# A change to a kernel

A Trainium2 kernel in Tile. Each change is traced through the code before it is run; then its result is given, and at the end why.

## The inputs

The reference program's inputs, by name, type and shape:

~~~text
x: float32 [12500, 64]
src: int32 [212500]
dst: int32 [212500]
edge_attr_64: float32 [212500, 64]
edge_weight1: float32 [212500, 1]
L0_gnn_conv1_Wl: float32 [64, 64]
L0_gnn_conv1_bl: float32 [64]
L0_gnn_conv1_Wr: float32 [64, 64]
L0_gnn_mlp_W1: float32 [64, 64]
L0_gnn_mlp_b1: float32 [64]
L0_gnn_mlp_W2: float32 [64, 64]
L0_gnn_mlp_b2: float32 [64]
L0_gnn_conv2_Wl: float32 [64, 64]
L0_gnn_conv2_bl: float32 [64]
L0_gnn_conv2_Wr: float32 [64, 64]
L1_gnn_u: float32 [16, 64]
L1_gnn_W1: float32 [128, 64]
L1_gnn_b1: float32 [64]
L1_gnn_g1: float32 [64]
L1_gnn_be1: float32 [64]
L1_gnn_W2: float32 [128, 64]
L1_gnn_b2: float32 [64]
L1_gnn_g2: float32 [64]
L1_gnn_be2: float32 [64]
L2_gnn_weight: float32 [64, 64]
L2_gnn_h_bias: float32 [64]
L3_gnn_W: float32 [64, 64]
L3_gnn_b: float32 [64]
~~~

## The kernel

This version passes the check below. Parts that the changes do not touch are left out, as marked.

~~~python
from contextlib import ExitStack
import concourse.bass as bass
import concourse.tile as tile
from concourse import mybir
from concourse._compat import with_exitstack
from concourse.masks import make_identity
F32 = mybir.dt.float32
I32 = mybir.dt.int32
BF16 = mybir.dt.bfloat16
F16 = mybir.dt.float16
AF = mybir.ActivationFunctionType
ALU = mybir.AluOpType
AX = mybir.AxisListType
ET = mybir.EngineType
PSUM = bass.MemoryType.PSUM
P = 128
F = 64
T3 = 3 * F
D = 4
G0 = 480
BIG = 4.0e6
J = 8
CH = P * J
W = 128
EPS = 1e-5
MARGIN = 64
# ... lines 27 to 29 left out
IN_RANGE = "a node index, a flag, or the number of windows between two node indices"
def edge_groups(n_edges):
    out, e = [], 0
    while e < n_edges or len(out) % J:
        n = min(2 * P, n_edges - e)
        assert n % 2 == 0
        out += [(e, n // 2), (e + n // 2, n // 2)]
        e += n
    return out
def static_windows(n_nodes, n_edges):
    last = -(-n_nodes // P) * P - 1
    out = []
    for e, n in edge_groups(n_edges):
        lo = e * n_nodes // n_edges - MARGIN
        hi = (e + n) * n_nodes // n_edges + MARGIN
        lo, hi = min(max(lo, 0), last), min(max(hi, 0), last)
        if n < P:
            hi = last
        out.append((lo // P, hi // P - lo // P + 1))
    return out
class Net:
    def __init__(self, tc, aps, n_edges):
        self.tc, self.nc = tc, tc.nc
        self.x, self.src, self.dst, self.att, self.ea, self.wts, self.wbd, self.cols, self.rows, self.wins, self.edst, self.esrc, self.out = aps
        self.E = n_edges
        self.N = self.x.shape[0]
        self.NB = -(-self.N // P)
        self.NP = self.NB * P
        self.NG = self.src.shape[1]
        self.NCH = self.NG // J
        self.full = self.N // P
        self.tail = self.N - self.full * P
    def constants(self, const):
        nc = self.nc
        NG = self.NG
        self.srci = const.tile([P, NG], I32, name="srci")
        nc.sync.dma_start(self.srci, self.src)
        self.wt = const.tile([F, 11, F], F32, name="wt")
        nc.sync.dma_start(self.wt, self.wts)
        self.wb = const.tile([P, P], F32, name="wb")
        nc.scalar.dma_start(self.wb, self.wbd)
        self.col = const.tile([P, 8], F32, name="col")
        nc.sync.dma_start(self.col, self.cols)
        self.row = const.tile([P, 4, F], F32, name="row")
        nc.scalar.dma_start(self.row, self.rows)
        self.ident = const.tile([P, P], F32, name="ident")
        make_identity(nc, self.ident)
        self.i64 = self.ident[0:F, 0:F]
        self.identb = const.tile([P, P], BF16, name="identb")
        nc.vector.tensor_copy(self.identb, self.ident)
        self.bad = const.tile([P, 4], F32, name="bad")
        nc.vector.memset(self.bad, 0.0)
        iota_i = const.tile([P, 4 * P], I32, name="iota_i")
        nc.gpsimd.iota(iota_i, pattern=[[1, 4 * P]], base=0, channel_multiplier=0)
        self.iota = const.tile([P, 3 * P], F32, name="iota")
        nc.vector.tensor_copy(self.iota, iota_i[:, 0 : 3 * P])
        self.ramp = {}
        for n in (2, 3):
            w = -(-n * P // 6) * 2
            ramp = const.tile([P, 3, w + 2], F16, name=f"ramp{n}")
            for r in range(3):
                nc.vector.tensor_copy(ramp[:, r, 0:w], iota_i[:, r * w : (r + 1) * w])
            self.ramp[n] = ramp[:, :, 0:w]
        self.line = const.tile([P, 4 * P], F16, name="line")
        nc.vector.tensor_copy(self.line, iota_i)
        self.drel = const.tile([P, NG], F32, name="drel")
        self.epst = const.tile([P, 1], F32, name="epst")
        nc.vector.memset(self.epst, EPS)
        self.w1 = const.tile([P, F], F32, name="w1")
        self.w2 = const.tile([P, F], F32, name="w2")
# ... lines 100 to 102 left out
        self.wlr2 = const.tile([F, 2 * F], F32, name="wlr2")
        nc.vector.tensor_copy(self.wlr2, self.wt[:, WL2 : WR2 + 1, :].rearrange("p a f -> p (a f)"))
    def check_windows(self, prep):
        nc = self.nc
        NG = self.NG
        dsti = prep.tile([P, NG], I32, name="dsti")
        nc.scalar.dma_start(dsti, self.dst)
        wn = prep.tile([P, 2, NG], F32, name="wn")
        nc.sync.dma_start(wn, self.wins)
        nc.vector.tensor_copy(self.drel, dsti)
        nc.vector.tensor_tensor(self.drel, self.drel, wn[:, 0, :], ALU.subtract)
        over = prep.tile([P, NG], F32, name="over")
        nc.vector.tensor_tensor(over, self.drel, wn[:, 1, :], ALU.is_ge)
        under = prep.tile([P, NG], F32, name="under")
        nc.vector.tensor_single_scalar(under, self.drel, 0.0, ALU.is_lt)
        nc.vector.tensor_tensor(over, over, under, ALU.max)
        nc.vector.tensor_reduce(self.bad[:, 0:1], over, AX.X, ALU.max)
    def verdict(self, pool, psum):
        nc = self.nc
        part = pool.tile([P, 1], F32, name="part")
        nc.vector.tensor_reduce(part, self.bad, AX.X, ALU.max)
        pt = psum.tile([1, P], F32, name="pt")
        nc.tensor.transpose(pt[0:1, :], part, self.ident)
        worst = pool.tile([1, 1], F32, name="worst")
        nc.vector.tensor_reduce(worst, pt[0:1, :], AX.X, ALU.max)
        badi = pool.tile([1, 1], I32, name="badi")
        nc.vector.tensor_single_scalar(badi, worst, 0.0, ALU.is_gt)
        return self.nc.values_load(
            badi[0:1, 0:1], min_val=0, max_val=1, skip_runtime_bounds_check_because=IN_RANGE
        )
    def row_bias(self, r, nb):
        return self.row[:, r, :][:, None, :].to_broadcast([P, nb, F])
    def affine(self, scale, bias, mean, var, gamma, beta):
        nc = self.nc
        nc.scalar.activation(scale, var, AF.Sqrt, bias=self.epst[0 : scale.shape[0], :])
        nc.vector.reciprocal(scale, scale)
        nc.vector.tensor_tensor(scale, scale, gamma, ALU.mult)
        nc.vector.tensor_tensor(bias, mean, scale, ALU.mult)
        nc.vector.tensor_tensor(bias, beta, bias, ALU.subtract)
    def edge_bn(self, pool, stats, n_stats):
        nc = self.nc
        col = self.col
        mv = pool.tile([P, 2], F32, name="mvh")
        nc.vector.bn_aggr(mv, stats[:, 0:n_stats, :].rearrange("p a b -> p (a b)"))
        mo = pool.tile([P, 2], F32, name="mo")
        nc.sync.dma_start(mo[0:F, :], mv[F:P, :])
        nc.scalar.dma_start(mo[F:P, :], mv[0:F, :])
        half = pool.tile([P, 3], F32, name="half")
        nc.vector.tensor_tensor(half[:, 0:2], mv, mo, ALU.add)
        nc.vector.tensor_single_scalar(half[:, 0:2], half[:, 0:2], 0.5, ALU.mult)
        nc.vector.tensor_tensor(half[:, 2:3], mv[:, 0:1], half[:, 0:1], ALU.subtract)
        nc.vector.tensor_tensor(half[:, 2:3], half[:, 2:3], half[:, 2:3], ALU.mult)
        nc.vector.tensor_tensor(half[:, 1:2], half[:, 1:2], half[:, 2:3], ALU.add)
        sb = pool.tile([P, 2], F32, name="sb")
        self.affine(sb[:, 0:1], sb[:, 1:2], half[:, 0:1], half[:, 1:2], col[:, G1 : G1 + 1], col[:, BE1 : BE1 + 1])
        return sb
    def tail_stats(self, stats, n_stats, h):
        for q in range(J // 2):
            n = edge_groups(self.E)[(self.NCH - 1) * J + 2 * q][1]
            if n:
                self.nc.vector.bn_stats(stats[:, n_stats, :], h[:, q * P : q * P + n])
                n_stats += 1
        return n_stats
def together(main, n_main, side, n_side, start=0):
    made = 0
    for i, _ in enumerate(main):
        want = n_side * max(0, i + 1 - start) // max(1, n_main - start)
        while made < want and next(side, None) is None:
            made += 1
    for _ in side:
        pass
@with_exitstack
def fast(ctx: ExitStack, net: Net):
    tc, nc = net.tc, net.nc
    N, NB, NP, NG, NCH, E = net.N, net.NB, net.NP, net.NG, net.NCH, net.E
    wt, col, ident, i64, row = net.wt, net.col, net.ident, net.i64, net.row
    wins = static_windows(N, E)
    bmax = max(b0 + n - 1 for b0, n in wins[:G0])
    dmin = min(b0 for b0, _ in wins[G0:])
    HB = NB // 2
    assert NB % 2 == 0 and G0 % J == 0 and dmin <= bmax + 1
    keep = ctx.enter_context(tc.tile_pool(name="keep", bufs=1))
    psum = ctx.enter_context(tc.tile_pool(name="psum", bufs=1, space=PSUM))
    dram = ctx.enter_context(tc.tile_pool(name="dram", bufs=1, space=bass.MemoryType.DRAM))
    node = ctx.enter_context(tc.tile_pool(name="node", bufs=3))
    X = keep.tile([P, NB, F], F32, name="X")
# ... lines 189 to 193 left out
    rdeg = keep.tile([P, NB], F32, name="rdeg")
    dinv = keep.tile([P, NB], F32, name="dinv")
    dinv2 = keep.tile([P, NB], F32, name="dinv2")
    t_adj = dram.tile([NB - dmin, P, NB * P], BF16, name="t_adj")
    def split(parts, t, rest):
        hi, mid, lo = parts
        nc.scalar.copy(hi, t)
        nc.vector.tensor_tensor(rest, t, hi, ALU.subtract)
        nc.scalar.copy(mid, rest)
        nc.vector.tensor_tensor(lo, rest, mid, ALU.subtract)
    def thirds(t):
        return [t[..., i * F : (i + 1) * F] for i in range(3)]
    def gather_pass(work, n_groups, message, done, m=T3, close=None, closed=()):
        first, last = {}, {}
        for g, (b0, n) in enumerate(wins[:n_groups]):
            for b in range(b0, b0 + n):
                first.setdefault(b, g)
                last[b] = g
        ps = {}
        msg = None
        for g, (b0, n) in enumerate(wins[:n_groups]):
            c, j = divmod(g, J)
            if j == 0:
                msg = message(c)
            oh = work.tile([P, 3 * P + 6], BF16, name="oh", bufs=8)
            ramp = net.ramp[max(n, 2)]
            nc.vector.tensor_scalar(
                oh[:, 0 : 3 * ramp.shape[2]], ramp, net.drel[:, g : g + 1], None, ALU.is_equal
            )
            for b in range(b0, b0 + n):
                if first[b] == g:
                    ps[b] = psum.tile([P, T3 + 1], F32, name="ps", tag="agg", bufs=3)
                nc.tensor.matmul(
                    ps[b][:, 0:m], oh[:, (b - b0) * P : (b - b0 + 1) * P], msg[:, j, 0:m],
                    start=first[b] == g, stop=last[b] == g and b not in closed,
                )
            for b in range(b0, b0 + n):
                if last[b] == g:
                    if b in closed:
                        close(b, ps[b], False)
                    done(b, ps.pop(b))
            if j == J - 1:
                yield
    def hybrid_pass(work, adj, t, xs, done, loops):
        def close(b, ps, start):
            left = (NB if b >= dmin else 0) + (1 if loops else 0)
            for h in range(2 if b >= dmin else 0):
                at = adj.tile([P, HB, P], BF16, name="at")
# ... lines 242 to 244 left out
                for s in range(HB):
                    left -= 1
                    nc.tensor.matmul(ps[:, 0:T3], at[:, s, :], xs[:, h * HB + s, :], start=start, stop=left == 0)
                    start = False
            if loops:
                nc.tensor.matmul(ps[:, 0:T3], net.identb, xs[:, b, :], start=start, stop=True)
        def dense():
            for b in range(bmax + 1, NB):
                ps = psum.tile([P, T3], F32, name="pd", tag="blk", bufs=2)
                close(b, ps, True)
                done(b, ps)
                yield
        closed = range(0 if loops else dmin, NB)
        sums = gather_pass(work, G0, gathered(work, t), done, close=close, closed=closed)
        together(sums, G0 // J, dense(), NB - 1 - bmax)
    def summed(ps):
        r = node.tile([P, F], F32, name="sum3")
        nc.vector.tensor_reduce(r, ps[:, 0:T3].rearrange("p (t f) -> p f t", t=3), AX.X, ALU.add)
        return r
    def rows_of(table, out, g):
        nc.gpsimd.indirect_dma_start(
            out=out,
            out_offset=None,
            in_=table,
            in_offset=bass.IndirectOffsetOnAxis(ap=net.srci[:, g : g + 1], axis=0),
        )
    def gathered(work, table, m=T3, dtype=BF16):
        def message(c):
            msg = work.tile([P, J, m], dtype, name="msg", tag=f"msg{m}", bufs=4)
            for j in range(J):
                rows_of(table, msg[:, j, :], c * J + j)
            return msg
        return message
    def split_messages(work, t):
        msg = work.tile([P, J, T3], BF16, name="parts", bufs=4)
        rest = work.tile([P, J, F], F32, name="rest", bufs=2)
        split(thirds(msg), t, rest)
        return msg
    def table(name, m=T3, dtype=BF16):
        return dram.tile([NP, m], dtype, name=name)
    def to_table(t, xs, b, r):
        rest = node.tile([P, F], F32, name="nrest")
        split(thirds(xs[:, b, :]), r, rest)
        nc.sync.dma_start(t[b * P : (b + 1) * P, :], xs[:, b, :])
    def layernorm(b):
        st = node.tile([P, 6], F32, name="st")
        mv = node.tile([P, 2], F32, name="mv")
        nc.vector.bn_stats(st, X[:, b, :])
        nc.vector.bn_aggr(mv, st)
        sd = node.tile([P, 1], F32, name="sd")
        nc.scalar.activation(sd, mv[:, 1:2], AF.Sqrt, bias=net.epst)
        nc.vector.reciprocal(sd, sd)
        shift = node.tile([P, 1], F32, name="shift")
        nc.vector.scalar_tensor_tensor(shift, mv[:, 0:1], -1.0, sd, ALU.mult, ALU.mult)
        nc.scalar.activation(X[:, b, :], X[:, b, :], AF.Identity, bias=shift, scale=sd)
    def transposed(t):
        m = t.shape[1]
        pt = psum.tile([P, P], F32, name="pxt", tag="a")
        nc.tensor.transpose(pt[0:m, :], t, ident)
        xt = node.tile([P, P], F32, name="xt")
        nc.scalar.copy(xt[0:m, :], pt[0:m, :])
        return xt[0:m, :]
    def times(b, weight):
        xt = transposed(X[:, b, :])
        pr = psum.tile([P, F], F32, name="pr", tag="c", bufs=2)
        nc.tensor.matmul(pr, xt, weight, start=True, stop=True)
        return pr
    def mean_and_own(b, ps):
        cat = node.tile([P, 2 * F], F32, name="cat")
        nc.scalar.activation(cat[:, 0:F], summed(ps), AF.Copy, scale=rdeg[:, b : b + 1])
        nc.scalar.copy(cat[:, F : 2 * F], X[:, b, :])
        return transposed(cat)
    LQ = 125
    LC = E // LQ
    RW = N // LQ // D
    assert LQ * LC == E and LQ * RW * D == N
    KEYS = NB * D
    W0 = dmin * P // D
    n_win = N // D
    def adjacency(kl):
        key = kl.tile([P, n_win], F32, name="key")
        low = kl.tile([P, n_win], F16, name="low")
        t_keys = dram.tile([2 * E + 2 * P], F32, name="t_keys")
        starts = kl.tile([P, RW], I32, name="starts")
        with tc.tile_pool(name="prep", bufs=1) as prep:
            d = prep.tile([LQ, LC + 1], I32, name="d")
            nc.scalar.dma_start(d, bass.AP(tensor=net.edst.tensor, offset=net.edst.offset, ap=[[LC, LQ], [1, LC + 1]]))
            s = prep.tile([LQ, LC], I32, name="s")
            nc.scalar.dma_start(s, net.esrc.rearrange("(q c) -> q c", c=LC))
            df = prep.tile([LQ, LC + 1], F32, name="df")
            nc.vector.tensor_copy(df, d)
            base = prep.tile([LQ, 1], I32, name="base")
            nc.gpsimd.iota(base, pattern=[[0, 1]], base=RW * D, channel_multiplier=-RW * D)
            basef = prep.tile([LQ, 1], F32, name="basef")
            nc.vector.tensor_copy(basef, base)
            rel = prep.tile([LQ, LC], F16, name="rel")
            nc.vector.tensor_scalar(rel, df[:, 0:LC], basef, None, ALU.add)
            yield
            tmp = prep.tile([LQ, LC], I32, name="tmp")
            nc.vector.tensor_tensor(tmp, df[:, 0:LC], df[:, 1 : LC + 1], ALU.is_gt)
            nc.vector.tensor_reduce(net.bad[0:LQ, 1:2], tmp, AX.X, ALU.max)
            yield
            less = prep.tile([LQ, 3 * RW + 1], F32, name="less")
            junk = prep.tile([LQ, LC], F16, name="junk")
            for k in range(3 * RW + 1):
                nc.vector.tensor_scalar(
                    junk, rel, float(D * k), None, ALU.is_lt, ALU.add, accum_out=less[:, k : k + 1]
                )
                if k % 4 == 3:
                    yield
            off = prep.tile([LQ, 1], F32, name="off")
            nc.vector.tensor_scalar(off, less[:, 3 * RW : 3 * RW + 1], float(LC), None, ALU.is_lt)
            nc.vector.tensor_tensor(net.bad[0:LQ, 2:3], less[:, 0:1], off, ALU.max)
            shifts = prep.tile([P, P + 2], F32, name="shifts")
            nc.vector.memset(shifts, 0.0)
            nc.vector.tensor_copy(shifts[:, 1 : P + 1], ident)
            pst = psum.tile([P, RW + 1], F32, name="pst", tag="a")
# ... lines 362 to 366 left out
            before = prep.tile([LQ, 1], I32, name="before")
            nc.gpsimd.iota(before, pattern=[[0, 1]], base=-LC, channel_multiplier=LC)
            beforef = prep.tile([LQ, 1], F32, name="beforef")
            nc.vector.tensor_copy(beforef, before)
            nc.vector.tensor_single_scalar(beforef, beforef, 0.0, ALU.max)
            st = prep.tile([LQ, RW + 1], F32, name="sts")
            nc.vector.tensor_scalar(st, pst[0:LQ, :], beforef, float(E), ALU.add, ALU.min)
            held = prep.tile([LQ, RW], F32, name="held")
            nc.vector.tensor_tensor(held, st[:, 1 : RW + 1], st[:, 0:RW], ALU.subtract)
            nc.vector.tensor_single_scalar(held, held, float(P), ALU.is_gt)
            nc.vector.tensor_reduce(net.bad[0:LQ, 3:4], held, AX.X, ALU.max)
            nc.vector.tensor_single_scalar(starts[0:LQ, :], st[:, 0:RW], 2.0, ALU.mult)
            yield
            kf = prep.tile([LQ, LC], F32, name="kf")
            pairs = prep.tile([LQ, LC, 2], F32, name="pairs")
            nc.vector.tensor_single_scalar(tmp, d[:, 0:LC], D.bit_length() - 1, ALU.arith_shift_right)
            nc.vector.tensor_single_scalar(kf, tmp, float(KEYS), ALU.mult)
            nc.vector.tensor_single_scalar(tmp, d[:, 0:LC], D - 1, ALU.bitwise_and)
            nc.vector.tensor_tensor(kf, kf, tmp, ALU.add)
            yield
            nc.vector.tensor_single_scalar(tmp, s, P.bit_length() - 1, ALU.arith_shift_right)
            nc.vector.scalar_tensor_tensor(kf, tmp, float(D), kf, ALU.mult, ALU.add)
            nc.vector.tensor_single_scalar(tmp, s, P - 1, ALU.bitwise_and)
            nc.vector.tensor_copy(pairs[:, :, 1], tmp)
            yield
            nc.gpsimd.iota(tmp, pattern=[[1, LC]], base=0, channel_multiplier=LC)
            nc.vector.tensor_scalar(df[:, 0:LC], tmp, float(G0 * P), BIG, ALU.is_lt, ALU.mult)
            nc.vector.tensor_tensor(pairs[:, :, 0], kf, df[:, 0:LC], ALU.add)
            nc.scalar.dma_start(t_keys[0 : 2 * E].rearrange("(q c) -> q c", c=2 * LC), pairs.rearrange("q c t -> q (c t)"))
            none = prep.tile([1, 2 * P], F32, name="none")
# ... lines 397 to 400 left out
        with tc.tile_pool(name="rows", bufs=1) as rows:
            first = rows.tile([LQ, RW], I32, name="first")
            nc.gpsimd.iota(first, pattern=[[KEYS, RW]], base=0, channel_multiplier=KEYS * RW)
            firstf = rows.tile([LQ, RW], F32, name="firstf")
            nc.vector.tensor_copy(firstf, first)
            edges = rows.tile([LQ, RW, P, 2], F32, name="edges")
            for r in range(RW):
                nc.gpsimd.indirect_dma_start(
                    out=edges[:, r, :, :].rearrange("q c t -> q (c t)"),
                    out_offset=None,
                    in_=t_keys.rearrange("(a b) -> a b", b=1),
                    in_offset=bass.IndirectOffsetOnAxis(ap=starts[0:LQ, r : r + 1], axis=0),
# ... lines 413 to 415 left out
            for r in range(RW):
                here = edges[:, r, :, 0]
                nc.vector.tensor_scalar(here, here, firstf[:, r : r + 1], None, ALU.subtract)
                pe = psum.tile([P, 2, P], F32, name="ped", tag="a")
                for i in range(2):
# ... lines 421 to 423 left out
                if r % 5 == 4:
                    yield
        yield "ready"
        with tc.tile_pool(name="build", bufs=1) as build:
            for b in range(dmin, NB):
                w0, w1 = b * P // D, min((b + 1) * P // D, n_win)
                a = build.tile([P, NB, P], BF16, name="a", bufs=2)
                if w1 < (b + 1) * P // D:
                    nc.vector.memset(a[:, :, (w1 - w0) * D : P], 0.0)
                for w in range(w0, w1):
                    i = (w - w0) % J
                    if i == 0:
                        n = min(J, w1 - w)
                        lows = build.tile([P, J, P], BF16, name="lows", bufs=3)
                        nc.vector.tensor_tensor(
                            lows[:, 0:n, :],
                            net.line[:, 0:P][:, None, :].to_broadcast([P, n, P]),
                            low[:, w : w + n][:, :, None].to_broadcast([P, n, P]),
                            ALU.is_equal,
                        )
                    keys = build.tile([P, KEYS], BF16, name="keys", bufs=4)
                    nc.vector.tensor_scalar(keys, net.line[:, 0:KEYS], key[:, w : w + 1], None, ALU.is_equal)
                    pb = psum.tile([P, KEYS], F32, name="pb", tag="blk", bufs=2)
                    nc.tensor.matmul(pb, lows[:, i, :], keys, start=True, stop=True)
# ... lines 448 to 454 left out
    def conv1(b, ps):
        nc.vector.tensor_single_scalar(rdeg[:, b : b + 1], ps[:, T3 : T3 + 1], 1.0, ALU.max)
        nc.vector.reciprocal(rdeg[:, b : b + 1], rdeg[:, b : b + 1])
        nc.vector.tensor_single_scalar(dinv2[:, b : b + 1], ps[:, T3 : T3 + 1], 1.0, ALU.add)
        h = mean_and_own(b, ps)
        for weight, bias, func in ((net.w1, BL1, AF.Relu), (wt[:, M1, :], BM1, AF.Relu), (wt[:, M2, :], BM2, AF.Identity)):
            p1 = psum.tile([F, P], F32, name="p1", tag="c", bufs=2)
            nc.tensor.matmul(p1, weight, h, start=True, stop=True)
            h = node.tile([F, P], F32, name="h1")
            nc.scalar.activation(h, p1, func, bias=col[0:F, bias : bias + 1])
        pr = psum.tile([P, 2 * F], F32, name="pr2", tag="c", bufs=2)
        nc.tensor.matmul(pr, h, net.wlr2, start=True, stop=True)
        to_table(t_h, xs, b, pr[:, 0:F])
        nc.vector.tensor_tensor(X[:, b, :], X[:, b, :], pr[:, F : 2 * F], ALU.add)
        nc.vector.tensor_tensor(X[:, b, :], X[:, b, :], row[:, RL2, :], ALU.add)
    t_x = table("t_x", T3 + 2)
    t_h = table("t_h")
    with tc.tile_pool(name="xs0", bufs=1) as xp:
        xs = xp.tile([P, NB, T3], BF16, name="xs")
        with tc.tile_pool(name="work0", bufs=1) as work, tc.tile_pool(name="kl", bufs=1) as kl:
            with tc.tile_pool(name="wins", bufs=1) as prep:
                net.check_windows(prep)
                XC = J
                for b0 in range(0, NB, XC):
                    nb = min(XC, NB - b0)
                    parts = prep.tile([P, XC, T3 + 2], BF16, name="xparts", bufs=2)
                    rest = prep.tile([P, XC, F], F32, name="xrest", bufs=2)
                    split(thirds(parts[:, 0:nb, :]), X[:, b0 : b0 + nb, :], rest[:, 0:nb, :])
                    nc.vector.memset(parts[:, 0:nb, T3 : T3 + 2], 1.0)
                    nc.sync.dma_start(t_x[b0 * P : (b0 + nb) * P, :].rearrange("(b p) f -> p b f", p=P), parts[:, 0:nb, :])
            made = adjacency(kl)
            sums = gather_pass(work, NG, gathered(work, t_x, T3 + 2), conv1, m=T3 + 1)
            ahead = 0
            for step in made:
                if step == "ready":
                    break
                if next(sums, 0) is None:
                    ahead += 1
            together(sums, NCH - ahead, made, n_build)
        nc.scalar.activation(dinv, dinv2, AF.Sqrt)
        nc.vector.reciprocal(dinv, dinv)
        nc.vector.reciprocal(dinv2, dinv2)
        t_y = table("t_y", F, F32)
        def conv2(b, ps):
            nc.vector.scalar_tensor_tensor(X[:, b, :], summed(ps), rdeg[:, b : b + 1], X[:, b, :], ALU.mult, ALU.add)
            layernorm(b)
            pr = times(b, wt[:, W1A, :])
            yr = node.tile([P, F], F32, name="yr")
            nc.vector.tensor_tensor(yr, pr, row[:, R1, :], ALU.add)
            nc.sync.dma_start(t_y[b * P : (b + 1) * P, :], yr)
        with tc.tile_pool(name="work1", bufs=1) as work, tc.tile_pool(name="adj1", bufs=3) as adj:
            hybrid_pass(work, adj, t_h, xs, conv2, False)
    HC = J // 2 * P
    t_e = dram.tile([NCH, P, HC], F32, name="t_e")
    t_a = table("t_a", F, F32)
    with tc.tile_pool(name="keep1", bufs=1) as keep1, tc.tile_pool(name="work2", bufs=2) as work:
        hT = keep1.tile([F, NP], F32, name="hT")
        stats = keep1.tile([P, NCH + J // 2, 6], F32, name="stats")
        n_stats = 0
        message = gathered(work, t_y, F, F32)
        for c in range(NCH):
            ec = work.tile([P, HC], F32, name="ec", bufs=3)
            nc.sync.dma_start(ec, net.ea[c])
            msg = message(c)
            pe = psum.tile([P, HC], F32, name="pe", tag="c", bufs=2)
            for q in range(J // 2):
                at = slice(q * P, (q + 1) * P)
                both = msg[:, 2 * q : 2 * q + 2, :].rearrange("p s f -> p (s f)")
                nc.tensor.matmul(pe[:, at], net.wb, ec[:, at], start=True, stop=False)
                nc.tensor.matmul(pe[:, at], both, ident, start=False, stop=True)
            h = work.tile([P, HC], F32, name="h", bufs=3)
            nc.scalar.copy(h, pe)
            nc.scalar.dma_start(t_e[c], h)
            if c < NCH - 1:
                nc.vector.bn_stats(stats[:, n_stats, :], h)
                n_stats += 1
            else:
                n_stats = net.tail_stats(stats, n_stats, h)
        sb = net.edge_bn(keep1, stats, n_stats)
        def silu_message(c):
            h = work.tile([P, HC], F32, name="h", bufs=3)
            nc.sync.dma_start(h, t_e[c])
            s = work.tile([P, HC], F32, name="s")
            nc.scalar.activation(s, h, AF.Sigmoid, bias=sb[:, 1:2], scale=sb[:, 0:1])
            z = work.tile([P, HC], F32, name="z")
            nc.vector.tensor_scalar(z, h, sb[:, 0:1], sb[:, 1:2], ALU.mult, ALU.add)
            nc.vector.tensor_tensor(z, z, s, ALU.mult)
            pm = psum.tile([P, HC], F32, name="pm", tag="blk", bufs=2)
            for q in range(J // 2):
                nc.tensor.transpose(pm[:, q * P : (q + 1) * P], z[:, q * P : (q + 1) * P], ident)
            return split_messages(work, pm.rearrange("p (j f) -> p j f", j=J))
        nst = keep1.tile([F, NB, 6], F32, name="nst")
        def update(b, ps):
            ct = mean_and_own(b, ps)
            ph = psum.tile([F, P], F32, name="ph", tag="c", bufs=2)
            nc.tensor.matmul(ph, net.w2, ct, start=True, stop=True)
            at = slice(b * P, (b + 1) * P)
            nc.scalar.activation(hT[:, at], ph, AF.Identity, bias=col[0:F, B2 : B2 + 1])
            nc.vector.bn_stats(nst[:, b, :], hT[:, b * P : min(b * P + P, N)])
        for _ in gather_pass(work, NG, silu_message, update):
            pass
        nmv = keep1.tile([F, 2], F32, name="nmv")
        nc.vector.bn_aggr(nmv, nst.rearrange("p a b -> p (a b)"))
        nsb = keep1.tile([F, 2], F32, name="nsb")
        net.affine(nsb[:, 0:1], nsb[:, 1:2], nmv[:, 0:1], nmv[:, 1:2], col[0:F, G2 : G2 + 1], col[0:F, BE2 : BE2 + 1])
        for b0 in range(0, NB, 4):
            nb = min(4, NB - b0)
            n = nb * P
            at = slice(b0 * P, b0 * P + n)
            s = work.tile([F, 4 * P], F32, name="ns", tag="wide", bufs=4)
            nc.scalar.activation(s[:, 0:n], hT[:, at], AF.Sigmoid, bias=nsb[:, 1:2], scale=nsb[:, 0:1])
            z = work.tile([F, 4 * P], F32, name="nz", tag="wide", bufs=4)
            nc.vector.tensor_scalar(z[:, 0:n], hT[:, at], nsb[:, 0:1], nsb[:, 1:2], ALU.mult, ALU.add)
            nc.vector.tensor_tensor(z[:, 0:n], z[:, 0:n], s[:, 0:n], ALU.mult)
            pz = psum.tile([P, 4, F], F32, name="pz", tag="agg", bufs=3)
            for i in range(nb):
# ... lines 571 to 573 left out
            st = node.tile([P, 4, 6], F32, name="st4", bufs=2)
            mv = node.tile([P, 4, 2], F32, name="mv4", bufs=2)
# ... lines 576 to 578 left out
            sd = node.tile([P, 4], F32, name="sd4", bufs=2)
            nc.scalar.activation(sd[:, 0:nb], mv[:, 0:nb, 1], AF.Sqrt, bias=net.epst)
            nc.vector.reciprocal(sd[:, 0:nb], sd[:, 0:nb])
            for i in range(nb):
                nc.vector.tensor_scalar(
                    X[:, b0 + i, :], X[:, b0 + i, :], mv[:, i, 0:1], sd[:, i : i + 1], ALU.subtract, ALU.mult
                )
            pt = psum.tile([F, 4 * P], F32, name="px4", tag="blk", bufs=2)
            for i in range(nb):
                nc.tensor.transpose(pt[:, i * P : (i + 1) * P], X[:, b0 + i, :], ident)
            xt = work.tile([F, 4 * P], F32, name="xt4", tag="wide", bufs=4)
            nc.scalar.copy(xt[:, 0:n], pt[:, 0:n])
            pr = psum.tile([P, 4, F], F32, name="pr4", tag="c", bufs=2)
            for i in range(nb):
                nc.tensor.matmul(pr[:, i, :], xt[:, i * P : (i + 1) * P], wt[:, WG2, :], start=True, stop=True)
            ar = work.tile([P, 4, F], F32, name="ar")
# ... lines 595 to 597 left out
    with tc.tile_pool(name="xs3", bufs=2) as xp:
        xs = xp.tile([P, NB, T3], BF16, name="xs")
        def weighted_sum(b, ps):
            nc.vector.tensor_tensor(X[:, b, :], X[:, b, :], summed(ps), ALU.add)
            layernorm(b)
            pr = times(b, wt[:, WG3, :])
            gr = node.tile([P, F], F32, name="gr")
            nc.vector.tensor_scalar(gr, pr, dinv[:, b : b + 1], None, ALU.mult)
            to_table(t_g, xs, b, gr)
        with tc.tile_pool(name="work3", bufs=1) as work:
            attf = work.tile([P, NG], F32, name="attf")
            nc.scalar.dma_start(attf, net.att)
            a_rows = gathered(work, t_a, F, F32)
            def weighted(c):
                msg = a_rows(c)
                by = attf[:, c * J : (c + 1) * J][:, :, None].to_broadcast([P, J, F])
                nc.vector.tensor_tensor(msg, msg, by, ALU.mult)
                return split_messages(work, msg)
            for _ in gather_pass(work, NG, weighted, weighted_sum):
                pass
        with tc.tile_pool(name="work4", bufs=1) as work, tc.tile_pool(name="adj4", bufs=3) as adj:
            for hop in range(3):
                final = hop == 2
                t_next = None if final else table(f"t_g{hop + 1}")
                xs_next = None if final else xp.tile([P, NB, T3], BF16, name="xs")
                def hopped(b, ps, final=final, t_next=t_next, xs_next=xs_next):
                    total = summed(ps)
                    if not final:
                        gr = node.tile([P, F], F32, name="gr")
                        nc.scalar.activation(gr, total, AF.Copy, scale=dinv2[:, b : b + 1])
                        to_table(t_next, xs_next, b, gr)
                        return
                    xb = X[:, b, :]
                    nc.vector.scalar_tensor_tensor(xb, total, dinv[:, b : b + 1], xb, ALU.mult, ALU.add)
                    nc.vector.tensor_tensor(xb, xb, row[:, RG3, :], ALU.add)
                    layernorm(b)
# ... lines 634 to 638 left out
def general(ctx: ExitStack, net: Net):
    tc, nc = net.tc, net.nc
    N, NB, NP, NG, NCH, E = net.N, net.NB, net.NP, net.NG, net.NCH, net.E
    wt, col, ident, i64, iota = net.wt, net.col, net.ident, net.i64, net.iota
    full, tail = net.full, net.tail
    groups = [(b, min(4, NB - b)) for b in range(0, NB, 4)]
    keep = ctx.enter_context(tc.tile_pool(name="gkeep", bufs=1))
    psum = ctx.enter_context(tc.tile_pool(name="gpsum", bufs=2, space=PSUM))
    dram = ctx.enter_context(tc.tile_pool(name="gdram", bufs=1, space=bass.MemoryType.DRAM))
    attf = keep.tile([P, NG], F32, name="gattf")
    nc.scalar.dma_start(attf, net.att)
    X = keep.tile([P, NB, F], F32, name="gX")
# ... lines 651 to 654 left out
    G = keep.tile([P, NB, F], F32, name="gG")
    aggT = keep.tile([F + 1, NP + W], F32, name="aggT")
    dinv = keep.tile([P, NB], F32, name="gdinv")
    dinv2 = keep.tile([P, NB], F32, name="gdinv2")
    pick = keep.tile([F + 1, F], F32, name="pick")
    nc.vector.memset(pick, 0.0)
    nc.vector.memset(pick[F : F + 1, :], 1.0)
    drel = keep.tile([P, NG], F32, name="gdrel")
    d3 = drel.rearrange("p (c j) -> p c j", j=J)
    lo = keep.tile([P, NCH], F32, name="lo")
    nspan = keep.tile([P, NCH], F32, name="nspan")
    with tc.tile_pool(name="gprep", bufs=1) as prep:
        dsti = prep.tile([P, NG], I32, name="gdsti")
        nc.scalar.dma_start(dsti, net.dst)
        nc.vector.tensor_copy(drel, dsti)
        for op, res in ((ALU.min, lo), (ALU.max, nspan)):
            part = prep.tile([P, NCH], F32, name="gpart", bufs=2)
            nc.vector.tensor_reduce(part, d3, AX.X, op)
            for c0 in range(0, NCH, P):
                n = min(P, NCH - c0)
                pt = psum.tile([P, P], F32, name="gpt", tag="a")
                nc.tensor.transpose(pt[0:n, :], part[:, c0 : c0 + n], ident)
                m1 = prep.tile([P, 1], F32, name="m1", bufs=2)
                nc.vector.tensor_reduce(m1[0:n, :], pt[0:n, :], AX.X, op)
                pb = psum.tile([P, P], F32, name="gpb", tag="b")
                nc.tensor.transpose(pb[:, 0:n], m1[0:n, :].to_broadcast([n, P]), ident[0:n, 0:n])
                nc.vector.tensor_copy(res[:, c0 : c0 + n], pb[:, 0:n])
    nc.vector.tensor_tensor(d3, d3, lo[:, :, None].to_broadcast([P, NCH, J]), ALU.subtract)
    nc.vector.tensor_tensor(nspan, nspan, lo, ALU.subtract)
    win = keep.tile([1, NCH], I32, name="win")
    nc.vector.tensor_copy(win, lo[0:1, :])
    count = keep.tile([1, NCH], I32, name="count")
    nc.vector.tensor_copy(count, nspan[0:1, :])
    nc.vector.tensor_single_scalar(count, count, W.bit_length() - 1, ALU.arith_shift_right)
    nc.vector.tensor_scalar(count, count, 1.0, None, ALU.add)
    work = ctx.enter_context(tc.tile_pool(name="gwork", bufs=1))
    node = ctx.enter_context(tc.tile_pool(name="gnode", bufs=2))
    def segment_sum(message, m=F, weighted=False):
        nc.vector.memset(aggT[0:m, :], 0.0)
        with tc.For_i(0, NCH, 1) as c:
# ... lines 695 to 699 left out
            pos = work.tile([1, 1], I32, name="pos")
            nc.vector.tensor_copy(pos, win[0:1, bass.ds(c, 1)])
            idx = work.tile([P, J], I32, name="idx")
            nc.vector.tensor_copy(idx, net.srci[:, here])
            rel = work.tile([P, J], F32, name="rel")
            nc.vector.tensor_copy(rel, drel[:, here])
            wgt = None
            if weighted:
                wgt = work.tile([P, J], F32, name="wgt")
                nc.vector.tensor_copy(wgt, attf[:, here])
            msg = work.tile([P, J, m], F32, name="gmsg", tag="gmsg")
            message(c, idx, msg)
            with tc.For_i(0, n_win, 1):
                oh = work.tile([P, J, W], F32, name="goh")
                for j in range(J):
                    if weighted:
                        nc.vector.tensor_scalar(
                            oh[:, j, :], iota[:, 0:W], rel[:, j : j + 1], wgt[:, j : j + 1], ALU.is_equal, ALU.mult
                        )
                    else:
                        nc.vector.tensor_scalar(oh[:, j, :], iota[:, 0:W], rel[:, j : j + 1], None, ALU.is_equal)
                pa = psum.tile([F + 1, W], F32, name="pa", tag="agg")
                for j in range(J):
                    nc.tensor.matmul(pa[0:m, :], msg[:, j, 0:m], oh[:, j, :], start=j == 0, stop=j == J - 1)
                at = nc.values_load(
                    pos, [ET.DVE], min_val=0, max_val=N, skip_runtime_bounds_check_because=IN_RANGE
                )
                acc = aggT[0:m, bass.ds(at, W)]
                nc.vector.tensor_tensor(acc, acc, pa[0:m, :], ALU.add)
                nc.vector.tensor_scalar(rel, rel, float(-W), None, ALU.add)
                nc.vector.tensor_scalar(pos, pos, float(W), None, ALU.add)
    def gathered(table, m=F):
        def message(c, idx, msg):
            if m > F:
                nc.vector.memset(msg[:, :, F:m], 1.0)
            for j in range(J):
                nc.gpsimd.indirect_dma_start(
                    out=msg[:, j, 0:F],
                    out_offset=None,
                    in_=table,
                    in_offset=bass.IndirectOffsetOnAxis(ap=idx[:, j : j + 1], axis=0),
                )
        return message
    def table(name):
        return dram.tile([NP, F], F32, name=name)
    def to_table(t, b0, nb, r):
        nc.sync.dma_start(t[b0 * P : (b0 + nb) * P, :].rearrange("(b p) f -> p b f", p=P), r)
    def x_transposed(b0, nb):
        pt = psum.tile([F, 4 * P], F32, name="gpxt", tag="a")
        for i in range(nb):
            nc.tensor.transpose(pt[:, i * P : (i + 1) * P], X[:, b0 + i, :], ident)
        xt = node.tile([F, 4 * P], F32, name="gxt")
        nc.scalar.copy(xt[:, 0 : nb * P], pt[:, 0 : nb * P])
        return xt
    def mean_transposed(b0, nb):
        n = nb * P
        at = slice(b0 * P, b0 * P + n)
        pd = psum.tile([F, 4 * P], F32, name="pd", tag="a")
        nc.tensor.matmul(pd[:, 0:n], pick, aggT[:, at], start=True, stop=True)
        rd = node.tile([F, 4 * P], F32, name="rd")
        nc.vector.tensor_single_scalar(rd[:, 0:n], pd[:, 0:n], 1.0, ALU.max)
        nc.vector.reciprocal(rd[:, 0:n], rd[:, 0:n])
        nc.vector.tensor_tensor(rd[:, 0:n], rd[:, 0:n], aggT[0:F, at], ALU.mult)
        return rd
    def to_rows(t, nb, weight):
        pr = psum.tile([P, 4, F], F32, name="gpr", tag="b")
        for i in range(nb):
            nc.tensor.matmul(pr[:, i, :], t[:, i * P : (i + 1) * P], weight, start=True, stop=True)
        return pr[:, 0:nb, :]
    def layernorm(b0, nb):
        st = node.tile([P, 4, 6], F32, name="gst")
        mv = node.tile([P, 4, 2], F32, name="gmv")
# ... lines 772 to 774 left out
        sd = node.tile([P, 4], F32, name="gsd")
        nc.scalar.activation(sd[:, 0:nb], mv[:, 0:nb, 1], AF.Sqrt, bias=net.epst)
        nc.vector.reciprocal(sd[:, 0:nb], sd[:, 0:nb])
        for i in range(nb):
# ... lines 779 to 782 left out
    pdeg = psum.tile([P, NB], F32, name="pdeg", tag="b")
# ... lines 784 to 790 left out
    for b0, nb in groups:
# ... lines 792 to 794 left out
        p1 = psum.tile([F, 4 * P], F32, name="gp1", tag="c")
        nc.tensor.matmul(p1[:, 0:n], wt[:, WR1, :], xt[:, 0:n], start=True, stop=False)
        nc.tensor.matmul(p1[:, 0:n], wt[:, WL1, :], mean[:, 0:n], start=False, stop=True)
        h = node.tile([F, 4 * P], F32, name="gh1", tag="t", bufs=3)
        nc.scalar.activation(h[:, 0:n], p1[:, 0:n], AF.Relu, bias=col[0:F, BL1 : BL1 + 1])
        for weight, bias, func in ((M1, BM1, AF.Relu), (M2, BM2, AF.Identity)):
            p2 = psum.tile([F, 4 * P], F32, name="gp2", tag="c")
            nc.tensor.matmul(p2[:, 0:n], wt[:, weight, :], h[:, 0:n], start=True, stop=True)
            h = node.tile([F, 4 * P], F32, name="gh2", tag="t", bufs=3)
            nc.scalar.activation(h[:, 0:n], p2[:, 0:n], func, bias=col[0:F, bias : bias + 1])
        hr = node.tile([P, 4, F], F32, name="ghr", tag="r")
# ... lines 806 to 812 left out
    for b0, nb in groups:
# ... lines 814 to 818 left out
        yr = node.tile([P, 4, F], F32, name="gyr", tag="r")
        nc.vector.tensor_tensor(yr[:, 0:nb, :], to_rows(xt, nb, wt[:, W1A, :]), net.row_bias(R1, nb), ALU.add)
        to_table(t_y, b0, nb, yr[:, 0:nb, :])
    HC = J // 2 * P
    t_e = dram.tile([NCH, P, HC], F32, name="gt_e")
    stats = keep.tile([P, NCH + J // 2, 6], F32, name="gstats")
    message = gathered(t_y)
    def edges(c):
        ec = work.tile([P, HC], F32, name="gec")
        h = work.tile([P, HC], F32, name="gh")
        idx = work.tile([P, J], I32, name="gidx")
        msg = work.tile([P, J, F], F32, name="gmsg2", tag="gmsg")
# ... lines 831 to 835 left out
        pe = psum.tile([P, HC], F32, name="gpe", tag="c")
# ... lines 837 to 848 left out
    sb = net.edge_bn(keep, stats, n_stats)
    def silu_message(c, idx, msg):
        h = work.tile([P, HC], F32, name="gh")
        nc.sync.dma_start(h, t_e[bass.ds(c, 1)].rearrange("a p n -> (a p) n"))
        s = work.tile([P, HC], F32, name="gs")
        nc.scalar.activation(s, h, AF.Sigmoid, bias=sb[:, 1:2], scale=sb[:, 0:1])
        z = work.tile([P, HC], F32, name="gz")
        nc.vector.tensor_scalar(z, h, sb[:, 0:1], sb[:, 1:2], ALU.mult, ALU.add)
        nc.vector.tensor_tensor(z, z, s, ALU.mult)
        pm = psum.tile([P, HC], F32, name="gpm", tag="c")
        for q in range(J // 2):
            nc.tensor.transpose(pm[:, q * P : (q + 1) * P], z[:, q * P : (q + 1) * P], ident)
        nc.scalar.copy(msg.rearrange("p j f -> p (j f)"), pm)
    segment_sum(silu_message)
    nst = keep.tile([F, len(groups), 6], F32, name="gnst")
    for g, (b0, nb) in enumerate(groups):
# ... lines 865 to 867 left out
        ph = psum.tile([F, 4 * P], F32, name="gph", tag="c")
# ... lines 869 to 873 left out
    nmv = keep.tile([F, 2], F32, name="gnmv")
    nc.vector.bn_aggr(nmv, nst.rearrange("p a b -> p (a b)"))
    nsb = keep.tile([F, 2], F32, name="gnsb")
    net.affine(nsb[:, 0:1], nsb[:, 1:2], nmv[:, 0:1], nmv[:, 1:2], col[0:F, G2 : G2 + 1], col[0:F, BE2 : BE2 + 1])
    t_a = table("gt_a")
    for b0, nb in groups:
        n = nb * P
        at = slice(b0 * P, b0 * P + n)
        s = node.tile([F, 4 * P], F32, name="gns", tag="t", bufs=3)
        nc.scalar.activation(s[:, 0:n], aggT[0:F, at], AF.Sigmoid, bias=nsb[:, 1:2], scale=nsb[:, 0:1])
        z = node.tile([F, 4 * P], F32, name="gnz", tag="t", bufs=3)
# ... lines 885 to 890 left out
        ar = node.tile([P, 4, F], F32, name="gar", tag="r")
# ... lines 892 to 894 left out
    def scaled(r, b0, nb, by):
        gb = G[:, b0 : b0 + nb, :]
        nc.vector.tensor_tensor(gb, r, by[:, b0 : b0 + nb][:, :, None].to_broadcast([P, nb, F]), ALU.mult)
        return gb
# ... lines 899 to 928 left out
def kernel_body(ctx: ExitStack, tc: tile.TileContext, aps, n_edges: int):
    nc = tc.nc
    net = Net(tc, aps, n_edges)
    const = ctx.enter_context(tc.tile_pool(name="const", bufs=1))
    net.constants(const)
    fast(net)
    with tc.tile_pool(name="check", bufs=1) as pool, tc.tile_pool(name="cpsum", bufs=1, space=PSUM) as psum:
        bad = net.verdict(pool, psum)
    with tc.If(bad > 0):
        general(net)
def kernel(**inputs):
# ... lines 940 to 943 left out
    N = a["x"].shape[0]
    E = a["src"].shape[0]
    NG = len(edge_groups(E))
    NCH = NG // J
    slot = np.concatenate([g * P + np.arange(n) for g, (_, n) in enumerate(edge_groups(E))])
    def by_group(v, fill):
        padded = np.full(NG * P, fill, v.dtype)
        padded[slot] = v.reshape(-1)
        return np.ascontiguousarray(padded.reshape(NG, P).T)
# ... lines 953 to 972 left out
    wins = np.array(static_windows(N, E), np.float32).T * P
# ... lines 974 to 989 left out
    args = [
        nc.dram_tensor(k, v.shape, mybir.dt.from_np(v.dtype), kind="ExternalInput").ap()
        for k, v in arrays.items()
    ]
    out = nc.dram_tensor("out_0", (N, F), F32, kind="ExternalOutput").ap()
# ... lines 995 to 999 left out
~~~

## The check

Each version is built for the chip and then run in the instruction-level simulator with its race detector on. The run must end, and the outputs must be finite and agree with the reference within bounds. A version can fail by a data race, a semaphore race, a deadlock, NaN or inf, wrong values, a read of memory that it has not written, or a refusal by the build. The simulator fills memory that was never written with NaN and refuses most reads of bytes that still belong to an earlier tile. Tile gives a tile its slot at its first write; tiles of one tag take their slots in the order in which the code first writes them, while other ready work may be reordered; a deadlock over slots is found when the kernel is built.

## Change 1, to the kernel above

~~~diff
--- before.py
+++ after.py
@@ -203,7 +203,11 @@
         nc.vector.tensor_tensor(lo, rest, mid, ALU.subtract)
     def thirds(t):
         return [t[..., i * F : (i + 1) * F] for i in range(3)]
-    def gather_pass(work, n_groups, message, done, m=T3, close=None, closed=()):
+    OW = 3 * P + 6
+    def one_hot(oh, g):
+        ramp = net.ramp[max(wins[g][1], 2)]
+        nc.vector.tensor_scalar(oh[:, 0 : 3 * ramp.shape[2]], ramp, net.drel[:, g : g + 1], None, ALU.is_equal)
+    def gather_pass(work, n_groups, message, done, m=T3, close=None, closed=(), ready=None):
         first, last = {}, {}
         for g, (b0, n) in enumerate(wins[:n_groups]):
             for b in range(b0, b0 + n):
@@ -215,11 +219,13 @@
             c, j = divmod(g, J)
             if j == 0:
                 msg = message(c)
-            oh = work.tile([P, 3 * P + 6], BF16, name="oh", bufs=8)
-            ramp = net.ramp[max(n, 2)]
-            nc.vector.tensor_scalar(
-                oh[:, 0 : 3 * ramp.shape[2]], ramp, net.drel[:, g : g + 1], None, ALU.is_equal
-            )
+            if ready is None:
+                oh = work.tile([P, OW], BF16, name="oh", bufs=8)
+                one_hot(oh, g)
+            else:
+                if j == 0:
+                    ohs = ready(c)
+                oh = ohs[:, j, :]
             for b in range(b0, b0 + n):
                 if first[b] == g:
                     ps[b] = psum.tile([P, T3 + 1], F32, name="ps", tag="agg", bufs=3)
@@ -512,7 +518,12 @@
         stats = keep1.tile([P, NCH + J // 2, 6], F32, name="stats")
         n_stats = 0
         message = gathered(work, t_y, F, F32)
+        t_oh = dram.tile([NCH, P, J * OW], BF16, name="t_oh")
         for c in range(NCH):
+            ohs = work.tile([P, J, OW], BF16, name="ohs", bufs=3)
+            for j in range(J):
+                one_hot(ohs[:, j, :], c * J + j)
+            nc.scalar.dma_start(t_oh[c], ohs.rearrange("p j w -> p (j w)"))
             ec = work.tile([P, HC], F32, name="ec", bufs=3)
             nc.sync.dma_start(ec, net.ea[c])
             msg = message(c)
@@ -534,11 +545,8 @@
         def silu_message(c):
             h = work.tile([P, HC], F32, name="h", bufs=3)
             nc.sync.dma_start(h, t_e[c])
-            s = work.tile([P, HC], F32, name="s")
-            nc.scalar.activation(s, h, AF.Sigmoid, bias=sb[:, 1:2], scale=sb[:, 0:1])
             z = work.tile([P, HC], F32, name="z")
-            nc.vector.tensor_scalar(z, h, sb[:, 0:1], sb[:, 1:2], ALU.mult, ALU.add)
-            nc.vector.tensor_tensor(z, z, s, ALU.mult)
+            nc.scalar.activation(z, h, AF.Silu, bias=sb[:, 1:2], scale=sb[:, 0:1])
             pm = psum.tile([P, HC], F32, name="pm", tag="blk", bufs=2)
             for q in range(J // 2):
                 nc.tensor.transpose(pm[:, q * P : (q + 1) * P], z[:, q * P : (q + 1) * P], ident)
@@ -551,7 +559,11 @@
             at = slice(b * P, (b + 1) * P)
             nc.scalar.activation(hT[:, at], ph, AF.Identity, bias=col[0:F, B2 : B2 + 1])
             nc.vector.bn_stats(nst[:, b, :], hT[:, b * P : min(b * P + P, N)])
-        for _ in gather_pass(work, NG, silu_message, update):
+        def one_hots(c):
+            ohs = work.tile([P, J, OW], BF16, name="ohs", bufs=3)
+            nc.scalar.dma_start(ohs, t_oh[c].rearrange("p (j w) -> p j w", j=J))
+            return ohs
+        for _ in gather_pass(work, NG, silu_message, update, ready=one_hots):
             pass
         nmv = keep1.tile([F, 2], F32, name="nmv")
         nc.vector.bn_aggr(nmv, nst.rearrange("p a b -> p (a b)"))
~~~

### Trace

1. The hunks, in order.
- Hunk 1 adds `OW = 3 * P + 6` = 390 and `one_hot(oh, g)`, which writes `oh[:, 0 : 3 * ramp.shape[2]]` on VectorE from `net.ramp` and `net.drel`; `gather_pass` gains `ready=None`.
- Hunk 2 keeps the tag `oh` (bufs=8, [128, 390] bf16) when `ready is None`, and otherwise takes `oh = ohs[:, j, :]` from `ready(c)` at j == 0.
- Hunk 3 adds the DRAM tile `t_oh` [NCH, 128, 3120] bf16 and, per chunk, an SBUF tile `ohs` [128, 8, 390] bf16 (pool `work2`, bufs=3), eight `one_hot` calls and a DMA of `ohs` to `t_oh[c]` from the ScalarE queue.
- Hunk 4 replaces Sigmoid, `tensor_scalar` and `tensor_tensor` by one `AF.Silu` activation into `z`; the tag `s` goes.
- Hunk 5 adds `one_hots(c)`, which loads `t_oh[c]` into a new `ohs` tile, and passes it as `ready`.
No PSUM tag and no explicit semaphore is touched.

2. Does `one_hot` choose the same ramp as the removed lines? The old line was `net.ramp[max(n, 2)]` with `(b0, n)` from `enumerate(wins[:n_groups])`. The new one is `wins[g][1]`, which is that same n for that g. The callers without `ready` therefore emit the same instruction into the same shape, since `OW` equals `3 * P + 6`.

3. How many columns does `one_hot` write? `constants` has `w = -(-n * P // 6) * 2` and `self.ramp[n] = ramp[:, :, 0:w]`.
- n = 2: -256 // 6 = -43, so w = 86 and 3w = 258 columns.
- n = 3: -384 // 6 = -64, so w = 128 and 3w = 384 columns.
Only keys 2 and 3 exist, so a call writes columns 0..257 or 0..383 of a row of 390. The unwritten tail is 132 or 6 columns. The constant 390 disagrees with both counts; it equals 3 × (128 + 2), the padded ramp width for n = 3, and is a tile width only. No branch reaches column 389.

4. Who read `oh` before the change? The matmul reads `oh[:, (b - b0) * P : (b - b0 + 1) * P]` for b - b0 < n. For n = 1 that is columns 0..127, for n = 2 up to 255 (below 258), for n = 3 up to 383 (below 384). The old code never touched the tail, so the tail did not need a writer.

5. Who reads `ohs` in hunk 3? The line is `nc.scalar.dma_start(t_oh[c], ohs.rearrange("p j w -> p (j w)"))`. Its source covers 8 × 390 = 3120 elements, 6240 bytes per partition, on all 128 partitions. Are all of these written under the name `ohs` first? The only writers are the eight `one_hot(ohs[:, j, :], c * J + j)` calls; no memset of `ohs` stands in the diff.
- c = 0: groups 0..7. Group 0 has lo = 0 after the clamp; row j = 0 gets 258 or 384 columns. At best the eight rows hold 8 × 384 = 3072 written elements, and flat elements 384..389, 774..779, and so on up to 3114..3119 have no writer: at least 48 elements, 96 bytes per partition.
- c = 1 and c = 2: the second and third slots of the tag, with the same gaps.
- c = 3 and any middle trip: a slot is reused, and the tail bytes still belong to an earlier tile or were never written.
- c = NCH - 1: groups with fewer than 128 edges get `hi = last`, the ramp is still key 2 or 3, and the gap remains.
The slot for c = 0 lies in `work2`, opened after `xs0`, `work0`, `kl`, `work1` and `adj1` have closed, so the tail bytes either belong to a tile of an earlier pool or were never written. In both cases the DMA on the very first trip reads bytes that `ohs` has not written, and this holds for every value of N and E and on every schedule.

6. What follows from that read? If the bytes belong to an earlier tile, the simulator refuses the read at the DMA. If the read were let through with NaN fill, the NaN would land in the tail columns of `t_oh[c]`, return through `one_hots`, and sit in columns that the matmuls of step 4 do not read. So NaN does not reach PSUM or an output by this path; the fault shows as the read itself. The tail bytes are very probably former tiles, because the earlier pools held large tiles such as `xs` and `a` in space that `work2` reuses.

7. Is the round trip through DRAM ordered and consistent? `t_oh[c]` is written once in the edge loop and read once in `one_hots(c)`, both as a Tile DRAM tile, so Tile tracks the read after the write. The layout `(j w)` with j = 8 is the same on both sides, source and destination are both bf16, and no cast is asked of the ScalarE queue. Group g = c × 8 + j is stored at row j of chunk c and fetched at `divmod(g, J)`, which matches.

8. Can the tag `ohs` deadlock? It has three slots, and both loops use the same shape. In the edge loop a tile is released after its store, which waits on its eight VectorE writes. In `gather_pass` tile c is written by its load and released after the matmuls of its eight groups; those need `msg` of chunk c and a slot of `agg`, neither of which depends on tile c + 3. The loads come after all the stores in code order, so each wait points backwards.

9. Space in `work2`: the tag `ohs` adds 3 × 6240 = 18720 bytes. The tag `oh` is no longer allocated in this pool (8 × 780 = 6240 bytes, before padding) and `s` goes (2 × 2048 = 4096 bytes). Net growth is about 8.4 KB per partition. The total with `hT` and `X` is not formed here.

10. The Silu hunk. The Trainium skill, "ScalarE: Activation LUTs", lists `Silu` among the functions and states that the engine computes func(scale × in + bias), which is the old z × sigmoid(z) with the same `sb` columns. `z` is written whole, [128, 512] fp32 in SBUF, before the transposes read it; that dependency moves from VectorE to ScalarE and Tile generates it. The removed VectorE lines carried only waits on `h`, `s` and `sb`, and the activation itself reads `h` and `sb`. The Trainium skill does not say what error the Silu table has. A small numeric difference would arise only in the pass after the edge loop.

11. Neighbours on VectorE in the edge loop: `one_hot` has one SBUF tensor and a pointer scalar, both from partition 0, next to `bn_stats`. No input starts in another quadrant, so the two-quadrant hang condition is not met.

12. Weighing. The certain finding is step 5: the store to `t_oh[0]` reads columns 384..389 at least of every row of `ohs`, which nothing writes. It comes before the Silu pass, so it precedes any numeric effect. A build refusal for space is possible but not shown. The forecast is a failure by a read of memory that was never written or still holds another tile's data, at the first store of `ohs`.

Verdict before the run: it reads memory that it has not written, or goes out of bounds (chance of passing: 9 in 100).

### Result

The version read memory that it had not written, or went out of bounds.

~~~text
RuntimeError: Attempt to read data for sbuf tensor ohs_40975 (id: 6626) accessed memory that's potentially conflicting with
  - at_40888 (line 247, id: 6616)
~~~

## Trying a fix

Step 5 found this fault: `ohs_40975` is the tile that the store to `t_oh[c]` reads whole, and its unwritten columns overlap `at_40888`, the `at` of `hybrid_pass`. A repair must write columns 258 to 389 before the store; filling them keeps both copies whole and contiguous.

~~~diff
--- before.py
+++ after.py
@@ -522,4 +522,5 @@
         for c in range(NCH):
             ohs = work.tile([P, J, OW], BF16, name="ohs", bufs=3)
+            nc.vector.memset(ohs[:, :, 2 * P + 2 : OW], 0.0)
             for j in range(J):
                 one_hot(ohs[:, j, :], c * J + j)
~~~

The memset writes columns 258 to 389 of all eight rows. With key 2, `one_hot` fills 0 to 257; with key 3 it overwrites 258 to 383 afterwards, in an order that Tile keeps. All 3120 elements then have a writer before the store, and the load returns a whole tile. No space is added. What remains is a fault hidden so far, chiefly the values from `AF.Silu` or its support in the simulator; passing is likely. Chance of passing: 83 in 100.

The patched version passed the check.

The run confirms that the store meets only written bytes (not run on a chip). The patch removes the refused read, to which only the check objects, and keeps the change's aims; it adds one `memset` per chunk, and the unused columns still travel to `t_oh` and back. "A repair must write columns 258 to 389" is false: key 3 already writes 258 to 383, and a store and a load of the written columns alone would also do.

## Why change 1 failed

The rule comes from the check: most reads of SBUF bytes that still belong to an earlier tile are refused, this DMA's among them, whether or not the values are used later. In the passing kernel `oh` had the same gap, but only the matmuls read it, within the written columns.

By the code, only the checker objects: the stale columns go to `t_oh` and back, and no matmul reads them (not run on a chip).

The trace in hindsight. Step 5 decided it, with the widths 258 and 384 from step 3; its counts hold.

Step 10 is false in "carried only waits on `h`, `s` and `sb`": the removed `tensor_tensor(z, z, s, ALU.mult)` also read `z`, which `tensor_scalar` had just written.

Step 6 guessed the earlier owner, "such as `xs` and `a`"; the message names `at`. It does not name the trip, so a refusal at the first trip stays likely only.

The space doubt of step 9 is settled: the version built. The patched version keeps `AF.Silu`, so in the simulator the outputs lie within bounds with it.

To carry over. When a tile that was read only through slices gains a wider read, such as a DMA of the whole tile, compare the columns that its writers cover with the columns that the new read covers, because padding that no one read before may now be read.
